# A change to a kernel

A Trainium2 kernel in raw Bass. Each change is traced through the code before it is run; then its result is given, and at the end why.

## The inputs

From the reference program:

~~~python
kernel_name = 'mk_adaln_d1_jaxref_r8_3bbc98'
_drawn_inputs = setup_inputs
def setup_inputs(seed: int=0):
    np.random.seed(seed)
    _w = jnp.asarray
    def _L0_attn_setup():
        import jax, jax.numpy as jnp
        import numpy as np
        EPS = 1e-06
        key = jax.random.key(seed)
        ks = jax.random.split(key, 8)
        b, n, d, h = (2, 256, 128, 16)
        std = 0.02
        x = jax.random.normal(ks[0], (b, n, d), jnp.float32)
        Wq = jax.random.normal(ks[1], (d, d), jnp.float32) * std
        Wk = jax.random.normal(ks[2], (d, d), jnp.float32) * std
        Wv = jax.random.normal(ks[3], (d, d), jnp.float32) * std
        Wo = jax.random.normal(ks[4], (d, d), jnp.float32) * std
        Wbet = jax.random.normal(ks[5], (d, h), jnp.float32) * std
        Wf = jax.random.normal(ks[6], (d, h), jnp.float32) * std
        norm_w = jnp.ones((d,), jnp.float32)
        return {'x': x, 'Wq': Wq, 'Wk': Wk, 'Wv': Wv, 'Wo': Wo, 'Wbet': Wbet, 'Wf': Wf, 'norm_w': norm_w}
    _L0_attn_in = _L0_attn_setup()
    def _L0_ffn_setup():
        import jax, jax.numpy as jnp
        import numpy as np
        B, S, DIM, FFN, E = (4, 256, 128, 512, 8)
        key = jax.random.key(seed)
        k0, k1, k2, k3 = jax.random.split(key, 4)
        scale = 0.02
        return {'hidden_states': jax.random.normal(k0, (B, S, DIM), jnp.float32), 'router_w': jax.random.normal(k1, (DIM, E), jnp.float32) * scale, 'router_b': jnp.zeros((E,), jnp.float32), 'w1': jax.random.normal(k2, (E, DIM, 2 * FFN), jnp.float32) * scale, 'w2': jax.random.normal(k3, (E, FFN, DIM), jnp.float32) * scale}
    _L0_ffn_in = _L0_ffn_setup()
    _L0_c = _w((lambda *s: np.random.randn(*s).astype(np.float32) * 0.05)(16, 128))
    _L0_wmod = _w((lambda *s: np.random.randn(*s).astype(np.float32) * 0.05)(128, 6 * 128) * 128 ** (-0.5))
    _d = {'L0_attn_x': _L0_attn_in['x'], 'L0_attn_Wq': _L0_attn_in['Wq'], 'L0_attn_Wk': _L0_attn_in['Wk'], 'L0_attn_Wv': _L0_attn_in['Wv'], 'L0_attn_Wo': _L0_attn_in['Wo'], 'L0_attn_Wbet': _L0_attn_in['Wbet'], 'L0_attn_Wf': _L0_attn_in['Wf'], 'L0_attn_norm_w': _L0_attn_in['norm_w'], 'L0_ffn_router_w': _L0_ffn_in['router_w'], 'L0_ffn_router_b': _L0_ffn_in['router_b'], 'L0_ffn_w1': _L0_ffn_in['w1'], 'L0_ffn_w2': _L0_ffn_in['w2'], 'L0_c': _L0_c, 'L0_wmod': _L0_wmod}
    _x0 = _d['L0_attn_x']
    _d['L0_attn_x'] = jax.random.normal(jax.random.fold_in(jax.random.key(seed), 1), (16, 256, 128), dtype=_x0.dtype)
    del _x0
    return _d
def setup_inputs(seed=0):
    import zlib
    import numpy as np
    out = dict(_drawn_inputs(seed))
    spreads = {'L0_attn_norm_w': (1.0, 0.6), 'L0_ffn_router_b': (0.0, 0.8)}
    factors = {'L0_attn_Wbet': 8.0,
     'L0_attn_Wf': 8.0,
     'L0_ffn_router_w': 8.0,
     'L0_ffn_w1': 8.0,
     'L0_ffn_w2': 8.0}
    for name, (base, spread) in spreads.items():
        noise = np.random.default_rng([zlib.crc32(name.encode()), seed]).standard_normal(out[name].shape)
        drawn = base * np.exp(spread * noise) if base else spread * noise
        out[name] = jnp.asarray(drawn.astype(out[name].dtype))
    for name, factor in factors.items():
        out[name] = (out[name] * factor).astype(out[name].dtype)
    return out
~~~

## The kernel

This version passes the check below. Parts that the changes do not touch are left out, as marked.

~~~python
from contextlib import ExitStack
import concourse.bass as bass
from concourse import mybir
F32 = mybir.dt.float32
I32 = mybir.dt.int32
U32 = mybir.dt.uint32
ALU = mybir.AluOpType
ACT = mybir.ActivationFunctionType
AX_X = mybir.AxisListType.X
P = 128
LN_EPS = 1e-5
K_EPS = 1e-12
O_EPS = 1e-6
def adaln_block(nc, x, Wq, Wk, Wv, Wo, Wbet, Wf, norm_w, router_w, router_b, w1, w2, c, wmod, out):
    B, N, D = x.shape
    H = Wbet.shape[1]
    HD = D // H
    E, _, F2 = w1.shape
    FF = F2 // 2
    FC = FF // P
    NHALF = 2
    HB = B // NHALF
    NTIME = N // P
    assert HB * H == P and N == 2 * P and D == P
    NT = HB * N // P
    PC = 2
    BB = HB // PC
# ... lines 28 to 31 left out
    GC = 4
    NG = NCH // GC
    SR = 8
    VR = 16
    KR = 2
    UR = 4
    NS = HD + C
    XR = 7
    YR = 13
    PG = NG - 2
    PREP = (3, 10)
    SOLVE = (11, 20)
    SOLVE_AT = {(2, 1): ((0, 3), (0, 2)), (3, 1): ((0, 1), (1, 3)), (4, 0): ((1, 2), (1, 1))}
    SOLVED_AT = {19: (0, 3), 20: (0, 2), 25: (0, 1), 26: (1, 3), 28: (1, 2), 29: (1, 1)}
    W_AT = (0, 2)
    Q_AT = (1, 5)
    QK_AT = (4, 6, 14, 24)
    AT_ROWS_GA = 9
    WOG_AT = {NCH // 2 + 9: (0,), NCH // 2 + 10: (1,), NCH // 2 + 11: (2, 3)}
    AT_DIAG = 15
    HC = NCH // 2
    EARLY = 2 * GC * C
    FRONT = ((0, 0), (0, 1), (1, 0), (0, 2), (0, 3), (1, 1), (1, 2), (1, 3))
    BEFORE_KEYS, BEFORE_UNITS = 5, 8
    OUT_AT = {0: (11, 11), 1: (15, 15), 2: (18, 18), 3: (23, 24), 4: (27, 29), 5: (30, 32), 6: (34, 35), 7: (36, 37),
              8: (41, 42), 9: (48, 49), 10: (51, 52), 11: (55, 56), 12: (58, 59), 13: (60, 62)}
    AT_SQUARES, AT_ROOT = HC + 5, HC + 7
    X1_AT = {HC + 13: (0,), HC + 14: (1, 2), HC + 15: (3,)}
    AT_ROWS = HC + 16
    ASKED = NTIME + NHALF + 1
    AT_SHIFT = (AT_ROWS + 2, AT_ROWS + 4)
    SHIFT_AT = {AT_ROWS + 3: (1,), AT_ROWS + 4: (3,)}
    H2_AT = {AT_ROWS + 3: (0,), AT_ROWS + 4: (1,), AT_ROWS + 5: (2,), AT_ROWS + 6: (3,)}
    AT_ROUTE, AT_SORT, AT_EXP = AT_ROWS + 5, AT_ROWS + 7, AT_ROWS + 10
    BURSTS = (0, 6, 11, NT)
    G_SCALE, G_SORT = 8, 13
    G_ATTEND, G_TURN = 9, 10
    F_ATTEND, F_ROOT, F_TURN = (3, 4), 6, (8, 10)
    SHARE = HB // 2
    F_ROUTE = F_TURN[1] + 2
    MOVE = 7
    SCAT = F_ROUTE - 2
    YIN = 12
    YACT = F_ROUTE + 1
    NF = NT + E - 1
    NFE = NF * P
    D1 = D + 1
    sorted_h = [nc.dram_tensor(f"sorted_h{s}", (NFE, D1), F32, kind="Internal").ap() for s in range(NTIME)]
    placed_y = [nc.dram_tensor(f"placed_y{s}", (NT * P + NFE, D), F32, kind="Internal").ap() for s in range(NTIME)]
    gate_h = nc.dram_tensor("gate_h", (B * D,), F32, kind="Internal").ap()
    x_t = x.rearrange("b (s p) d -> p (b s) d", p=P)
    out_t = out.rearrange("b (s p) d -> s p b d", p=P)
    with ExitStack() as ctx:
        def sb(name, shape, dt=F32):
            return ctx.enter_context(nc.sbuf_tensor(name, shape, dt))
        sems = {}
        def sem(name, h=None):
            key = name if h is None else f"{name}{h}"
            if key not in sems:
                sems[key] = ctx.enter_context(nc.semaphore(key))
            return sems[key]
        X = sb("X", [P, B * N // P, D])
        XNB = sb("XN", [P, NT, D])
        big = sb("big", [P, 12288])
        RAW = [big[:, r * 3072:(r + 1) * 3072].rearrange("p (d x t) -> p d x t", d=HD, x=3) for r in range(2)]
        TMP = big[:, 6144:7680]
        L = big[:, 7680:8192].rearrange("p (n a) -> p n a", n=SCH)
        QK = big[:, 9216:12288]
        QKV = big[:, 9216:12288].rearrange("p (r b x t) -> p r b x t", r=2, b=BB, x=3)
        W1 = big[:, 0:E * F2].rearrange("p (e f) -> p e f", e=E)
        W2 = big[:, E * F2:12288].rearrange("p (e c d) -> p e c d", e=E, c=FC)
        ph = sb("ph", [P, 2048])
        HT = ph[:, 0:1024].rearrange("p (r t) -> p r t", r=2)
        BFT = ph[:, 1024:2048].rearrange("p (r b t) -> p r b t", r=2, b=BB)
        WOG = ph[:, :].rearrange("p (b d) -> p b d", b=B)
        WP = sb("WP", [P, 3, D])
        WBF = sb("WBF", [P, H, 2])
        WBFR = sb("WBFR", [P, 2, H])
        WO = sb("WO", [P, D])
# ... lines 111 to 116 left out
        GATE = sb("GATE", [B, 2, D])
        ID = sb("ID", [P, P])
# ... lines 119 to 128 left out
        ST = [sb(f"ST{h}", [P, KR, HD, GC, HD]) for h in range(NHALF)]
# ... lines 130 to 137 left out
        yy = sb("yy", [P, NT])
        y2 = sb("y2", [P, NT])
        lg = RT[:, 0:128].rearrange("p (t e) -> p t e", t=NT)
        lm = sb("lm", [P, NT])
        lmx = sb("lmx", [P, NT])
        oh = RT[:, 128:256].rearrange("p (t e) -> p t e", t=NT)
        exc = RT[:, 512:640].rearrange("p (e t) -> p e t", e=E)
        msk = sb("msk", [P, E, NT])
        rev = sb("rev", [P, E])
        i128 = sb("i128", [P, NT])
        ij = sb("ij", [P, NF])
        one8 = sb("one8", [P, E])
        cu8 = sb("cu8", [P, E])
        cmp = sm[:, 6, 0:NF * E].rearrange("p (j e) -> p j e", j=NF)
        cmn = RT[:, 640:768].rearrange("p (e t) -> p e t", e=E)
        ex = RT[:, 768:896].rearrange("p (t e) -> p t e", t=NT)
        ZERO = sb("ZERO", [P, D])
        texf = sb("texf", [P, NF])
        PLACES = texf
        posf = sb("posf", [P, NT])
        place = sb("place", [P, 2 * NF], U32)
        maxp = [sb(f"maxp{h}", [P, NT]) for h in range(NHALF)]
        tex = [sb(f"tex{h}", [P, NF], I32) for h in range(NHALF)]
        pos = [sb(f"pos{h}", [P, NT], U32) for h in range(NHALF)]
        bank = [ctx.enter_context(nc.psum_tensor(f"bank{i}", [P, 512], F32)) for i in range(8)]
        ATT_BANKS = [[bank[i] for i in (4, 5, 0, 1)], [bank[i] for i in (4, 5, 4, 5)]]
        TURN_BANKS = [[bank[i] for i in (0, 1, 0, 1)], [bank[i] for i in (4, 5, 4, 5)]]
        BACK_BANKS = [[bank[4]] * 4, TURN_BANKS[1]]
        LG_BANK = [bank[5][:, 0:NT * E], bank[0][:, P:P + NT * E]]
        RANK_BANK = [bank[4], bank[4]]
        def staged_w(h, n):
            return bank[2 + n // GC % 2][:, h * 2 * GC * C * HD + n % GC * C * HD:][:, 0:C * HD].rearrange("p (i k) -> p i k", i=C)
        def staged_k(h, n):
            return bank[2 + n // GC % 2][:, (h * 2 + 1) * GC * C * HD + n % GC * C * HD:][:, 0:C * HD].rearrange("p (k i) -> p k i", i=C)
        block = ctx.enter_context(nc.Block())
        k1 = K_[1][:, :, :].rearrange("p t d -> p (t d)")
        WM = k1[:, 0:6 * D].rearrange("p (j f) -> p j f", j=6)
        CROW = k1[0:B, 6 * D:7 * D]
        CE = k1[0:B, 7 * D:8 * D]
        GTMP = k1[0:B, 8 * D:10 * D].rearrange("p (j d) -> p j d", j=2)
        OT = [X_[h][:, 0:P // 2, :].rearrange("p t d -> p (t d)").rearrange("p (b t) -> p b t", b=HB) for h in range(NHALF)]
        flatx = [X_[h][:, :, :].rearrange("p t d -> p (t d)") for h in range(NHALF)]
        H2 = [[flatx[h][:, HB * P + s * HB * D1:HB * P + (s + 1) * HB * D1].rearrange("p (n d) -> p n d", d=D1)
               for h in range(NHALF)] for s in range(NTIME)]
        YG = [[K_[h][:, s * P:(s + 1) * P, :].rearrange("p t d -> p (t d)").rearrange("p (n d) -> p n d", n=HB)
               for h in range(NHALF)] for s in range(NTIME)]
        OV = [[Q_[h][:, s * P:(s + 1) * P, :].rearrange("p t d -> p (t d)").rearrange("p (v t) -> p v t", v=HD)
               for h in range(NHALF)] for s in range(NTIME)]
        XG = [X[:, :, :].rearrange("p (b s) d -> p s b d", s=NTIME)[:, s, :, :] for s in range(NTIME)]
        XN1 = X_[1][:, P:2 * P, :].rearrange("p t d -> p (t d)").rearrange("p (n d) -> p n d", n=NT)
        XN = [XNB[:, :, :], XN1]
        SM = [sm, XNB[:, :, :].rearrange("p n d -> p (n d)").rearrange("p (x t) -> p x t", x=8)]
        SQO = [[XNB[:, h * HB:(h + 1) * HB, :].rearrange("p n d -> p (n d)").rearrange("p (v t) -> p t v", v=HD) for h in range(NHALF)],
               [flatx[h][:, HB * P + HB * D1:2 * HB * P + HB * D1].rearrange("p (t v) -> p t v", v=HD) for h in range(NHALF)]]
        flatq = [Q_[h][:, :, :].rearrange("p t d -> p (t d)") for h in range(NHALF)]
        XS = flatq[0][:, 0:XR * D1].rearrange("p (r d) -> p r d", r=XR)
        XST = flatq[1][:, 0:3 * P].rearrange("p (r d) -> p r d", r=3)
        YS = flatq[1][:, 3 * P:3 * P + YR * D].rearrange("p (r d) -> p r d", r=YR)
        flats = [S_[h][:, :, :, :].rearrange("p n v k -> p (n v k)") for h in range(NHALF)]
        GU = [flats[0], ST[0][:, :, :, :, :].rearrange("p r k n v -> p (r k n v)"), flats[1]]
# ... lines 198 to 206 left out
        def move_outputs(queue, s, halves, blocks=range(HB)):
            for h in halves:
                queue.wait_ge(sem(f"ov_ready{h}_", s), 1)
                if s == 0:
                    queue.wait_ge(sem("prod_ready", h), NG // 2)
                else:
                    queue.wait_ge(sem("att_ps", 0), 4)
                for b in blocks:
                    queue.dma_start(OT[h][:, b, :], OV[s][h][b * H:(b + 1) * H, :, :]).then_inc(sem(f"ot_in{h}_", s), 16)
# ... lines 216 to 247 left out
        def load_y(queue, s, q):
            if q == 0:
                for g in range((s + 1) * NF - YR, (s + 1) * NF):
                    queue.wait_ge(sem(f"ys_out{g % YR}"), 16 * (g // YR + 1))
# ... lines 252 to 342 left out
        def _(sp):
# ... lines 344 to 394 left out
            for s in range(NTIME):
                rows = sorted_h[s].rearrange("(n p) d -> p n d", p=P)
                sp.dma_start(rows[:, :, 0:D], ZERO[:, :].unsqueeze(1).broadcast_to([P, NF, D])).then_inc(sem("padded", s), 16)
                with nc.allow_non_contiguous_dma(reason="places of the padding rows"):
                    sp.dma_start(rows[:, :, D:D1], PLACES[:, :].unsqueeze(2)).then_inc(sem("padded", s), 16)
# ... lines 400 to 404 left out
            sp.dma_start(W2, w2.rearrange("e (c p) d -> p e c d", p=P)).then_inc(sem("w2_in"), 16)
            move_outputs(sp, 0, [0])
            for g in range(NTIME * NF):
# ... lines 408 to 410 left out
                if g >= XR:
                    sp.wait_ge(sem("xst_ready"), g - XR + 1)
                    sp.wait_ge(sem("place_ready"), g - XR + 1)
                sp.dma_start(XS[:, g % XR, :], sorted_h[s][j * P:(j + 1) * P, :]).then_inc(sem(f"xs_in{g % XR}"), 16)
                if g == MOVE - 1:
                    move_outputs(sp, 1, [0], range(SHARE))
                if g == MOVE:
                    move_outputs(sp, 1, [1])
                if g == NF - 2:
                    sp.wait_ge(sem("gates_out"), 16)
                    sp.wait_ge(sem("att_ps", 1), 4)
                    sp.dma_start(GB[:, :, :].rearrange("p b d -> p (b d)"),
                                 gate_h.rearrange("(a x) -> a x", a=1).broadcast_to([P, B * D])).then_inc(sem("gb_in"), 16)
# ... lines 424 to 433 left out
        def _(pe):
            pe.wait_ge(sem("const_set"), 1)
            pe.wait_ge(sem("ce_ready"), 1)
            pe.transpose(bank[0][:, 0:B], CE[:, :], ID[0:B, 0:B]).then_inc(sem("mod_ps"), 1)
# ... lines 438 to 442 left out
            for i, j in enumerate((2, 5)):
                m = pe.matmul(bank[5][0:B, i * D:(i + 1) * D], CT_[:, :], WM[:, j, :], start=True, stop=True)
            m.then_inc(sem("mod_ps"), 1)
            def turn_rows(k):
                s, h, pc = block_of(k)
                pe.wait_ge(sem("xn_ready", s), HB * h + BB * (pc + 1))
# ... lines 449 to 452 left out
                for i in range(BB):
                    m = pe.transpose(bank[(0, 7)[k % 2]][:, i * P:(i + 1) * P], XN[s][:, HB * h + BB * pc + i, :], ID[:, :])
# ... lines 455 to 470 left out
            def sum_front_squares():
                pe.wait_ge(sem("ksq"), NHALF)
                for k in range(HD):
                    m = pe.matmul(bank_vectors(1, 0)[0], ID[:, :], front_squares()[:, k, :], start=(k == 0), stop=(k == HD - 1))
# ... lines 475 to 487 left out
            def turn_weights():
# ... lines 489 to 491 left out
                pe.transpose(bank[4][:, 0:P], WO[:, :], ID[:, :])
                pe.transpose(bank[4][:, P:P + B], GATE[:, 0, :], ID[0:B, 0:B]).then_inc(sem("wo_ps"), 1)
            def weigh_columns():
# ... lines 495 to 499 left out
                for b in range(B):
# ... lines 501 to 504 left out
                    m = pe.matmul(bank[(5, 0, 1, 4)[b // 4]][:, b % 4 * D:(b % 4 + 1) * D], WO[:, :], WOG[:, b, :], start=True, stop=True)
                    if b % 4 == 3:
                        m.then_inc(sem("wo_ps"), 1)
            def sum_outputs(g, h):
# ... lines 509 to 513 left out
                for i in range(HD):
                    pe.matmul(ps, ID[:, :], prod_o[:, k % 2, i, :], start=(i == 0), stop=False, skip_group_check=True)
                for d in range(C):
                    o4 = ps.rearrange("p (n i v) -> p n i v", n=GC, i=C)[:, :, d:C, :]
                    r4 = prod_o[:, k % 2, HD + d, :].rearrange("p (n i v) -> p n i v", n=GC, i=C)[:, :, d:C, :]
                    m = pe.matmul(o4, ID[:, :], r4, start=False, stop=(d == C - 1), skip_group_check=True)
                m.then_inc(sem("o_ps"), 1)
            def sum_queries(j):
# ... lines 522 to 531 left out
                for k in range(HD):
                    m = pe.matmul(bank[7 if j == 1 else 5][:, 0:pairs], ID[:, :], query_terms(j)[:, k, :], start=(k == 0), stop=(k == HD - 1))
                m.then_inc(sem("qk_ps"), 1)
            def sum_keys(h):
# ... lines 536 to 541 left out
                for k in range(HD):
                    m = pe.matmul(bank[4][:, 0:pairs], ID[:, :], key_terms()[:, k, :], start=(k == 0), stop=(k == HD - 1))
                m.then_inc(sem("kk_ps"), 1)
            def solve(h, i):
# ... lines 546 to 550 left out
                pe.matmul(solved_sum(h, i), ID[:, :], solved_row(h, i), start=True, stop=False)
                for j in range(i):
                    m = pe.matmul(solved_sum(h, i), ID[:, :], solved_products(h, j)[:, :, i - j - 1, :], start=False, stop=(j == i - 1))
                m.then_inc(sem("solved_ps"), 1)
            def attend(s, q):
                h = q // 2
                if q % 2 == 0:
                    pe.wait_ge(sem(f"ot_in{h}_", s), 16 * HB)
# ... lines 559 to 563 left out
                for i in range(4):
                    b = 4 * q + i
                    ps = ATT_BANKS[s][q][:, i * P:(i + 1) * P]
                    m = pe.matmul(ps, OT[h][:, b % HB, :], WOG[:, b, :], start=True, stop=(s == 1))
                    if s == 0:
                        m = pe.matmul(ps, ID[:, :], XG[0][:, b, :], start=False, stop=True)
                m.then_inc(sem("att_ps", s), 1)
            def turn_rows2(k):
# ... lines 572 to 582 left out
                for i in range(4):
                    m = pe.transpose(TURN_BANKS[s][q][:, i * P:(i + 1) * P], XNB[:, 4 * q + i, :], ID[:, :])
# ... lines 585 to 592 left out
            def turn_back(k):
# ... lines 594 to 596 left out
                for i in range(4):
                    m = pe.transpose(BACK_BANKS[s][q][:, i * P:(i + 1) * P], H2T[:, k % 2, i * P:(i + 1) * P], ID[:, :])
# ... lines 599 to 606 left out
            def sum_key_squares(h):
                pe.wait_ge(sem("ksq"), NHALF + h + 1)
                pe.wait_ge(sem("beta_ready", h), 3)
                for k in range(HD):
                    m = pe.matmul(bank_vectors(h, 1)[0], ID[:, :], key_squares(h, 1)[:, k, :], start=(k == 0), stop=(k == HD - 1))
                m.then_inc(sem("norms_ps"), 1)
            def sum_output_squares(h):
                pe.wait_ge(sem("sqo"), h + 1)
                pe.wait_ge(sem("prep_done", 1), C)
                for v in range(HD):
                    m = pe.matmul(norm_sums()[:, h * P:(h + 1) * P], ID[:, :], SQO[0][h][:, :, v], start=(v == 0), stop=(v == HD - 1))
# ... lines 618 to 634 left out
                        attend(0, q)
                for h in range(NHALF):
                    sum_outputs(g, h)
                    if g == G_SCALE and h == 0:
                        for hh in range(NHALF):
                            sum_output_squares(hh)
                    for hh, i in SOLVE_AT.get((g, h), ()):
                        solve(hh, i)
                    if g == G_TURN + 1 and h == 0:
                        rank(0)
                if g == G_TURN:
                    for q in range(3):
                        turn_rows2(q)
                    weigh_experts(0)
                    turn_back(0)
                    turn_rows2(3)
                    weigh_experts(1)
                    turn_back(1)
                    for q in (2, 3):
                        weigh_experts(q)
                    for q in (2, 3):
                        turn_back(q)
            pe.wait_ge(sem("w1_in"), 16)
            pe.wait_ge(sem("w2_in"), 16)
            pe.wait_ge(sem("h2_evac"), 4)
            for h in range(NHALF):
                pe.wait_ge(sem("u_ready", h), NCH)
            G = NTIME * NF
            def turn_x(g):
                pe.wait_ge(sem(f"xs_in{g % XR}"), 16 * (g // XR + 1))
                if g >= 1:
                    pe.wait_ge(sem("xst_ready"), g)
                pe.transpose(bank[0][:, 0:P], XS[:, g % XR, 0:D], ID[:, :]).then_inc(sem("xt_ps"), 1)
            def hidden(g):
                pe.wait_ge(sem("w1_copied"), g + 1)
                if g == 1:
                    pe.wait_ge(sem("o_evac"), NG * NHALF)
                pe.wait_ge(sem("xst_ready"), g + 1)
                for k in range(2):
                    if g >= 2:
                        pe.wait_ge(sem("silu_a") if k == 0 else sem("gu_ready"), g - 1)
                    for c in range(FC):
                        f = (k * FC + c) * P
                        m = pe.matmul(bank[(1, 6)[g % 2] + k][:, c * P:(c + 1) * P], W1E[g % 2][:, f:f + P], XST[:, g % 3, :],
                                      start=True, stop=True)
                    m.then_inc(sem("h_ps"), 1)
                    if k == 0 and g + 2 < G and g + 2 not in (NF, NF + 1):
                        turn_x(g + 2)
            def second(g):
                s, j = divmod(g, NF)
                if j == 0:
                    pe.wait_ge(sem("tex_ready"), s + 1)
                expert = pe.value_load(tex[s][0:1, j:j + 1], min_val=0, max_val=E - 1)
                pe.wait_ge(sem("gu_ready"), g + 1)
                if g >= 1:
                    pe.wait_ge(sem("ys_ready"), g)
                for c in range(FC):
                    m = pe.matmul(bank[3][:, 0:D], GU[g % 3][:, c * P:(c + 1) * P], W2[:, bass.ds(expert, 1), c, :],
                                  start=(c == 0), stop=(c == FC - 1))
                m.then_inc(sem("y_ps"), 1)
            for g in range(2):
                turn_x(g)
            for g in range(G + 2):
                if g == NF:
                    for k in (2, 1):
                        second(g - k)
                    for k in range(2):
                        turn_x(g + k)
                if g < G:
                    hidden(g)
                if g >= 2 and g not in (NF, NF + 1):
                    second(g - 2)
                if g in F_ATTEND:
                    for q in (0, 1):
                        attend(1, 2 * F_ATTEND.index(g) + q)
                if g in F_TURN:
                    for q in (0, 1):
                        turn_rows2(4 + 2 * F_TURN.index(g) + q)
                if g - 1 in F_TURN:
                    for q in (0, 1):
                        weigh_experts(4 + 2 * F_TURN.index(g - 1) + q)
                        turn_back(4 + 2 * F_TURN.index(g - 1) + q)
                if g == F_ROUTE:
                    rank(1)
        @block.gpsimd
        def _(pool):
            done = [0]
            def link(ins):
# ... lines 723 to 725 left out
            pool.memset(ID[:, :], 0.0)
# ... lines 727 to 731 left out
            pool.affine_select(out=ID[:, :], in_=ID[:, :], compare_op=ALU.not_equal, fill=1.0, base=0,
# ... lines 733 to 801 left out
            def place_rows(s):
                for h in range(NHALF):
                    if s == 0:
                        pool.wait_ge(sem("prod_ready", h), NG // 2 + 1)
                    else:
                        pool.wait_ge(sem("root_in"), ASKED)
                    link(pool.iota(H2[s][h][:, :, D:D1], [[P, HB], [0, 1]], base=h * HB * P, channel_multiplier=1,
                                   allow_small_or_imprecise_dtypes=True))
            def sort_rows(s, burst):
                first, end = BURSTS[burst:burst + 2]
                if burst == 0:
                    pool.wait_ge(sem("pos_ready"), s + 1)
                    pool.wait_ge(sem("h2_evac"), 4 * (s + 1))
                    pool.wait_ge(sem("padded", s), 32)
                else:
                    pool.wait_ge(sem("scattered", s), 16 * first)
                for t in range(first, end):
                    pool.indirect_dma_start(sorted_h[s], bass.IndirectOffsetOnAxis(ap=pos[s][:, t:t + 1], axis=0),
                                            H2[s][t // HB][:, t % HB, :], None).then_inc(sem("scattered", s), 16)
            first, rest = slice(0, EARLY), slice(EARLY, P)
            for k in range(NHALF * PC):
                pool.wait_ge(sem("proj_evac"), part(k, 3))
                for i in range(BB):
                    move_gates(pool, k, i)
                if k == PC:
                    weigh_values(0, 0)
            weigh_keys(0, 0)
            decay_keys(0, 0, first)
            pool.wait_ge(sem("prep_done", 0), 1)
            weigh_values(1, 0)
            weigh_keys(1, 0)
            decay_keys(1, 0, first)
            decay_keys(0, 0, rest)
            multiply_queries(0, 0)
            decay_keys(1, 0, rest)
            multiply_queries(1, 0)
            for h in range(NHALF):
                weigh_values(h, 1)
                decay_queries(h, 0)
            for g in range(PG):
                for h in range(NHALF):
                    make_products(pool, g, h)
                    if g == G_SORT:
                        if h == 0:
                            place_rows(0)
                        sort_rows(0, h)
                if g == G_SORT:
                    sort_rows(0, 2)
                if g in W_AT:
                    h = W_AT.index(g)
                    multiply_keys(h)
                    weigh_keys(h, 1)
                    multiply_queries(h, 1)
                    decay_keys(h, 1)
                if g in Q_AT:
                    decay_queries(Q_AT.index(g), 1)
                if g == G_SCALE:
                    pool.wait_ge(sem("roots_ready"), 2 * NHALF + NTIME + 1)
                    for h in range(NHALF):
                        scale_outputs(pool, 0, h)
                    move_outputs(pool, 0, [1])
                if g == G_TURN:
                    pool.wait_ge(sem("x1_ready", 0), 4)
                    pool.wait_ge(sem("roots_ready"), 2 * NHALF + NTIME + 2)
                    for t in range(NT // 2, NT):
                        pool.tensor_scalar(XNB[:, t, :], XG[0][:, t, :], mv[:, t, 0:1], yy[:, t:t + 1], ALU.subtract, ALU.mult)\
                            .then_inc(sem("xn2_pool"), 1)
            for g in range(NTIME * NF):
                pool.wait_ge(sem("ys_ready"), g + 1)
                pool.wait_ge(sem("place_ready"), g + 1)
                pool.indirect_dma_start(placed_y[g // NF], bass.IndirectOffsetOnAxis(ap=place[:, g:g + 1], axis=0),
                                        YS[:, g % YR, :], None).then_inc(sem(f"ys_out{g % YR}"), 16)
                if g == 0:
                    place_rows(1)
                if g == SCAT:
                    for burst in range(len(BURSTS) - 1):
                        sort_rows(1, burst)
                    pool.wait_ge(sem("scattered", 1), 16 * NT)
                if g in (SCAT + 5, SCAT + 10):
                    pool.wait_ge(sem(f"ys_out{g % YR}"), 16 * (g // YR + 1))
        @block.scalar
        def _(act):
            act.wait_ge(sem("c_in"), 16)
            act.activation(CE[:, :], CROW[:, :], ACT.Silu).then_inc(sem("ce_ready"), 1)
            act.wait_ge(sem("mod_ps"), 1)
            act.activation(CT_[:, :], bank[0][:, 0:B], ACT.Copy).then_inc(sem("mod_ready"), 1)
            act.wait_ge(sem("mod_ps"), 2)
            m4 = bank[1][:, 0:4 * B].rearrange("p (j b) -> p j b", j=4)
            act.activation(MOD[:, :, :], m4, ACT.Copy).then_inc(sem("mod_ready"), 1)
            act.wait_ge(sem("mod_ready"), 2)
            for j in (1, 3):
                act.activation(MOD[:, j, :], MOD[:, j, :], ACT.Identity, bias=1.0).then_inc(sem("mod_ready"), 1)
            asked = [0]
            def root(half, src, eps, sums=None, count=1):
                if sums is None:
                    asked[0] += 1
                    act.wait_ge(sem("root_in"), asked[0])
# ... lines 899 to 901 left out
            def shift(k):
# ... lines 903 to 908 left out
                for i in range(BB):
                    b = h * HB + BB * pc + i
                    act.activation(HT[:, k % 2, i * P:(i + 1) * P], bank[(0, 7)[k % 2]][:, i * P:(i + 1) * P], ACT.Identity,
                                   scale=MOD[:, 1, b:b + 1], bias=MOD[:, 0, b:b + 1]).then_inc(sem("ht_evac"), 1)
            def evacuate_part(k, i):
                act.wait_ge(sem("proj_ps"), part(k, i))
                if i < 3:
                    act.activation(QKV[:, k % 2, :, i, :], bank[1 + i][:, :].rearrange("p (b t) -> p b t", b=BB), ACT.Copy if i == 1 else ACT.Silu)\
                        .then_inc(sem("proj_evac"), 1)
                else:
                    act.activation(BFT[0:2 * H, k % 2, :, :], bank[4][0:2 * H, :].rearrange("p (b t) -> p b t", b=BB), ACT.Copy)\
# ... lines 920 to 935 left out
            def gates(h, s):
# ... lines 937 to 942 left out
                act.activation(beta, beta, ACT.Copy, scale=2.0).then_inc(sem("beta_ready", h), 1)
                if s == 1:
                    act.activation(bank_vectors(h, 1)[3], slice_vectors(h, s)[1], ACT.Copy).then_inc(sem("beta_ready", h), 1)
            def copy_queries(h, s):
                landed(act, s, h)
                act.activation(slice_rows(Q_[h], s), RAW[h][:, :, 2, :].rearrange("p d t -> p t d"), ACT.Copy).then_inc(sem("q_raw", h), 1)
# ... lines 949 to 977 left out
            def query_evac(j):
                act.wait_ge(sem("qk_ps"), j + 1)
                for d, ps in enumerate(query_sums(j)):
                    last = act.activation(query_rows(j, d), ps, ACT.Copy)
                last.then_inc(sem("qk_evac"), 1)
            def ubar(h, n):
# ... lines 984 to 987 left out
                act.activation(p1[h][:, n % UR:n % UR + 2, :, :, HD],
                               X_[h][:, n * C:(n + 2) * C, 0:HD].rearrange("p (n i) v -> p n v i", n=2), ACT.Copy)\
                    .then_inc(sem("ubar_in", h), 1)
            def stage(h, g):
# ... lines 992 to 998 left out
                act.activation(side[:, 0:GC * C * HD].rearrange("p (t k) -> p t k", k=HD), X_[h][:, t, HD:2 * HD], ACT.Copy)\
# ... lines 1000 to 1003 left out
                act.activation(side[:, GC * C * HD:2 * GC * C * HD].rearrange("p (n k i) -> p n k i", n=GC, k=HD),
                               keys[:, t, :].rearrange("p (n i) k -> p n k i", n=GC), ACT.Copy).then_inc(sem("staged"), 1)
            def decay(h, n):
                act.wait_ge(sem("s_ready", h), n + 1)
                act.activation(p2[h][:, :, :, C], S_[h][:, n % SR, :, :], ACT.Copy, scale=GAM[h][:, n:n + 1])\
                    .then_inc(sem("state_in", h), 1)
            def keep_states(g, h):
# ... lines 1011 to 1019 left out
                act.activation(dst.rearrange("p k n v -> p n v k"), S_[h][:, n:n + GC, :, :], ACT.Copy).then_inc(sem("kept", h), 1)
            def keep_weights(h):
# ... lines 1022 to 1024 left out
                for d in range(C):
                    src = PD[h][:, d, PG * GC * C:].rearrange("p (n i) -> p n i", i=C)[:, :, d:C]
                    last = act.activation(rows[:, d, :].rearrange("p (n i) -> p n i", i=C)[:, :, d:C], src, ACT.Copy)
                last.then_inc(sem("weights_in"), 1)
            def out_group(g, h):
# ... lines 1030 to 1032 left out
                act.activation(K_[h][:, g * GC * C:(g + 1) * GC * C, :],
                               bank[6 + k % 2][:, 0:GC * C * HD].rearrange("p (t v) -> p t v", v=HD), ACT.Copy)\
# ... lines 1035 to 1044 left out
            def copy_x1(q):
                act.wait_ge(sem("att_ps", 0), q + 1)
                act.activation(XG[0][:, 4 * q:4 * q + 4, :], ATT_BANKS[0][q][:, :].rearrange("p (n d) -> p n d", n=4), ACT.Copy)\
# ... lines 1048 to 1060 left out
            def rows(k):
# ... lines 1062 to 1065 left out
                act.activation(H2[s][q // 2][:, q % 2 * 4:q % 2 * 4 + 4, 0:D], BACK_BANKS[s][q][:, :].rearrange("p (n d) -> p n d", n=4), ACT.Copy)\
# ... lines 1067 to 1079 left out
            def solved(h, i):
                act.wait_ge(sem("solved_ps"), (C - 1) * h + C - i)
                act.activation(solved_row(h, i), solved_sum(h, i), ACT.Copy).then_inc(sem("prep_done", h), 1)
            def evacuate_weights():
                act.wait_ge(sem("wo_ps"), 1)
                act.activation(WO[:, :], bank[4][:, 0:P], ACT.Copy).then_inc(sem("wo_turned"), 1)
                act.activation(GCOL[:, :], bank[4][:, P:P + B], ACT.Copy).then_inc(sem("wo_turned"), 1)
            def spread_gates(b):
# ... lines 1088 to 1090 left out
                act.activation(WOG[:, b, :], ID[:, :], ACT.Copy, scale=GCOL[:, b:b + 1]).then_inc(sem("gate_diag"), 1)
            def scale_columns(q):
                act.wait_ge(sem("wo_ps"), q + 2)
                act.activation(WOG[:, 4 * q:4 * q + 4, :], bank[(5, 0, 1, 4)[q]][:, :].rearrange("p (n d) -> p n d", n=4), ACT.Copy,
                               scale=NW[:, 0:1]).then_inc(sem("wo_turned"), 1)
            for n in range(NCH):
# ... lines 1097 to 1102 left out
                if AT_ROWS < n <= AT_ROWS + 2:
                    scale_rows(n - AT_ROWS - 1)
# ... lines 1105 to 1143 left out
                if n == AT_ROWS:
                    root(yy[:, :], mv[:, :, 1], LN_EPS)
                for q in X1_AT.get(n, ()):
                    copy_x1(q)
                if n == AT_EXP:
                    exponentials(0)
                    for h in range(NHALF):
                        keep_weights(h)
            G = NTIME * NF
            def silu(g):
                act.wait_ge(sem("h_ps"), 2 * g + 1)
                if g >= 3:
                    act.wait_ge(sem("y_ps"), g - 2)
                act.activation(GU[g % 3], bank[(1, 6)[g % 2]][:, :], ACT.Silu).then_inc(sem("silu_a"), 1)
            def copy_w1(g):
                s, j = divmod(g, NF)
                if g == 0:
                    act.wait_ge(sem("w1_in"), 16)
                if j == 0:
                    act.wait_ge(sem("tex_ready"), s + 1)
                if g >= 2:
                    act.wait_ge(sem("h_ps"), 2 * (g - 1))
                else:
                    act.wait_ge(sem("u_ready", g), NCH)
                expert = act.value_load(tex[s][0:1, j:j + 1], min_val=0, max_val=E - 1)
                act.activation(W1E[g % 2].unsqueeze(1), W1[:, bass.ds(expert, 1), :], ACT.Copy).then_inc(sem("w1_copied"), 1)
            def ys(g):
                act.wait_ge(sem("y_ps"), g + 1)
                if g >= YR:
                    act.wait_ge(sem(f"ys_out{g % YR}"), 16 * (g // YR))
                act.activation(YS[:, g % YR, :], bank[3][:, 0:D], ACT.Copy).then_inc(sem("ys_ready"), 1)
            for h in range(NHALF):
                out_group(NG - 2, h)
            for h in range(NHALF):
                copy_w1(h)
            for h in range(NHALF):
                out_group(NG - 1, h)
                squares(1, h)
            root(sm[:, 4, :], sm[:, 2, :], O_EPS)
            for g in range(G):
                if g - 2 in F_TURN:
                    for q in (0, 1):
                        rows(4 + 2 * F_TURN.index(g - 2) + q)
                silu(g)
                if g == 1:
                    move_outputs(act, 1, [0], range(SHARE, HB))
                if g + 2 < G:
                    copy_w1(g + 2)
                if 2 <= g < YACT + 2:
                    ys(g - 2)
                if g == F_ROOT:
                    root(yy[:, :], mv[:, :, 1], LN_EPS)
                if g == NF - 1:
                    exponentials(1)
        @block.vector
        def _(dve):
            done = [0]
            def link(ins):
                done[0] += 1
                ins.then_inc(sem("dve_link"), 1)
                dve.wait_ge(sem("dve_link"), done[0])
            def settle(ins):
                done[0] += 1
                count = done[0]
                ins.then_inc(sem("dve_link"), 1)
                yield
                dve.wait_ge(sem("dve_link"), count)
            def now(work):
                for _ in work:
                    pass
            roots, asked = [0], [0]
            def ask_root(ins):
                roots[0] += 1
                asked[0] += 1
                count = asked[0]
                ins.then_inc(sem("root_in"), 1)
# ... lines 1220 to 1258 left out
            g2 = bank[5][0:B, 0:2 * D].rearrange("p (j d) -> p j d", j=2)
# ... lines 1260 to 1504 left out
            def slots(count):
                for _ in range(count):
                    yield
# ... lines 1508 to 1512 left out
                yield from after_chunk(SOLVE[0])
                for d in range(1, C):
                    yield from key_products(0, 1, d)
                yield from after_chunk(SOLVE[0] + 1)
                yield from invert(0)
                yield from multiply_solved(0)
                yield from unit_keys(1, 1)
                yield
                yield from decay_factors(1, 1)
                yield from after_chunk(SOLVE[1])
                for d in range(1, C):
                    yield from key_products(1, 1, d)
                yield from invert(1)
                yield from multiply_solved(1)
            def first_slice_rows():
                yield from after_chunk(AT_ROOT)
                roots[0] += 1
                yield from rsqrt(norm_sums(), O_EPS, sm[:, 4, :], sm[:, 4, :], bank[4][:, 2 * P:4 * P])
                for n, parts in X1_AT.items():
                    yield from after_chunk(n)
                    for q in parts:
                        yield from stats2(q)
                yield from variances()
                yield from slots(3)
                yield from rsqrt(mv[:, :, 1], LN_EPS, yy[:, :], yy[:, :], y2[:, :])
                shifts()
                yield from after_chunk(AT_SHIFT[0] - 1)
                yield from slots(NHALF * 2)
                shift2(0)
                yield from after_chunk(AT_SHIFT[1] - 1)
                yield
                shift2(2)
                yield from after_chunk(AT_ROUTE - 1)
                yield from slots(3)
                yield from logits(0)
                yield from route(0)
                yield from after_chunk(AT_SORT - 1)
                yield from slots(2)
                yield from sort(0)
                yield from sorted_places(0)
                yield from tiles_experts(0)
            def between():
                yield from second_preparation()
                yield from first_slice_rows()
            other = between()
            for n in range(NCH):
                for step in (from_state, sum_u, outer, next_state):
                    if step in (outer, next_state) and n == NCH - 1:
                        continue
                    for h in range(NHALF):
                        step(h, n)
                        next(other, None)
                chunk[0] = n
                for h in range(NHALF):
                    if n == PG * GC + GC + 1 + h:
                        make_products(dve, PG, h)
            now(other)
            for h in range(NHALF):
                make_products(dve, NG - 1, h)
            G = NTIME * NF
            def xst(g):
                dve.wait_ge(sem("xt_ps"), g + 1)
                if g >= 3:
                    dve.wait_ge(sem("h_ps"), 2 * (g - 2))
                dve.tensor_copy(XST[:, g % 3, :], bank[0][:, 0:P]).then_inc(sem("xst_ready"), 1)
                dve.wait_ge(sem(f"xs_in{g % XR}"), 16 * (g // XR + 1))
                dve.tensor_copy(place[:, g:g + 1], XS[:, g % XR, D:D1]).then_inc(sem("place_ready"), 1)
            def gate_u(g):
                dve.wait_ge(sem("silu_a"), g + 1)
                dve.wait_ge(sem("h_ps"), 2 * g + 2)
                dve.tensor_tensor(GU[g % 3], GU[g % 3], bank[(2, 7)[g % 2]][:, :], ALU.mult)\
                    .then_inc(sem("gu_ready"), 1)
            def ys(g):
                dve.wait_ge(sem("y_ps"), g + 1)
                if g >= YR:
                    dve.wait_ge(sem(f"ys_out{g % YR}"), 16 * (g // YR))
                dve.tensor_copy(YS[:, g % YR, :], bank[3][:, 0:D]).then_inc(sem("ys_ready"), 1)
            def finish(s, q):
                if s == 0 and q == 0:
                    dve.wait_ge(sem("gb_in"), 16)
                dve.wait_ge(sem(f"y_in{q}"), 16 * (s + 1))
                yg = YG[s][q // 2]
                if s == 0:
                    for b in range(4 * q, 4 * q + 4):
                        last = dve.scalar_tensor_tensor(out=yg[:, b % HB, :], in0=yg[:, b % HB, :], scalar=maxp[s][:, b:b + 1],
                                                        in1=GB[:, b, :], op0=ALU.mult, op1=ALU.mult)
                else:
                    y4 = yg[:, q % 2 * 4:q % 2 * 4 + 4, :]
                    last = dve.tensor_tensor(y4, y4, GB[:, 4 * q:4 * q + 4, :], ALU.mult)
                link(last)
                xr = XG[s][:, 4 * q:4 * q + 4, :]
                dve.tensor_tensor(xr, xr, yg[:, q % 2 * 4:q % 2 * 4 + 4, :], ALU.add).then_inc(sem("out_ready"), 1)
            now(sums_of_squares(0))
            xst(0)
            now(sums_of_squares(1))
            xst(1)
            for g in range(G + 3):
                if g == NF:
                    for k in (3, 2, 1):
                        ys(g - k)
                    for k in range(2):
                        xst(g + k)
                elif g >= YACT + 3 and g not in (NF + 1, NF + 2):
                    if g == YACT + 3:
                        dve.wait_ge(sem("ys_ready"), YACT)
                    ys(g - 3)
                if g + 2 < G and g + 2 not in (NF, NF + 1):
# ... lines 1620 to 1685 left out
~~~

## The check

Each version is built for the chip and then run in the instruction-level simulator with its race detector on. The run must end, and the outputs must be finite and agree with the reference within bounds. A version can fail by a data race, a semaphore race, a deadlock, NaN or inf, wrong values, a read of memory that it has not written, or a refusal by the build. The simulator fills memory that was never written with NaN and refuses most reads of bytes that still belong to an earlier tile.

## Change 1, to the kernel above

~~~diff
--- before.py
+++ after.py
@@ -72,6 +72,7 @@
     MOVE = 7
     SCAT = F_ROUTE - 2
     YIN = 12
+    YP = 4
     YACT = F_ROUTE + 1
     NF = NT + E - 1
     NFE = NF * P
@@ -165,6 +166,8 @@
         BACK_BANKS = [[bank[4]] * 4, TURN_BANKS[1]]
         LG_BANK = [bank[5][:, 0:NT * E], bank[0][:, P:P + NT * E]]
         RANK_BANK = [bank[4], bank[4]]
+        TURNED = [bank[0][:, 0:P], bank[0][:, 2 * P:3 * P]]
+        RESULTS = [bank[3][:, i * D:(i + 1) * D] for i in range(YP)]
         def staged_w(h, n):
             return bank[2 + n // GC % 2][:, h * 2 * GC * C * HD + n % GC * C * HD:][:, 0:C * HD].rearrange("p (i k) -> p i k", i=C)
         def staged_k(h, n):
@@ -662,9 +665,9 @@
             G = NTIME * NF
             def turn_x(g):
                 pe.wait_ge(sem(f"xs_in{g % XR}"), 16 * (g // XR + 1))
-                if g >= 1:
-                    pe.wait_ge(sem("xst_ready"), g)
-                pe.transpose(bank[0][:, 0:P], XS[:, g % XR, 0:D], ID[:, :]).then_inc(sem("xt_ps"), 1)
+                if g >= 2:
+                    pe.wait_ge(sem("xst_ready"), g - 1)
+                pe.transpose(TURNED[g % 2], XS[:, g % XR, 0:D], ID[:, :]).then_inc(sem("xt_ps"), 1)
             def hidden(g):
                 pe.wait_ge(sem("w1_copied"), g + 1)
                 if g == 1:
@@ -686,10 +689,10 @@
                     pe.wait_ge(sem("tex_ready"), s + 1)
                 expert = pe.value_load(tex[s][0:1, j:j + 1], min_val=0, max_val=E - 1)
                 pe.wait_ge(sem("gu_ready"), g + 1)
-                if g >= 1:
-                    pe.wait_ge(sem("ys_ready"), g)
+                if g >= YP:
+                    pe.wait_ge(sem("ys_ready"), g - YP + 1)
                 for c in range(FC):
-                    m = pe.matmul(bank[3][:, 0:D], GU[g % 3][:, c * P:(c + 1) * P], W2[:, bass.ds(expert, 1), c, :],
+                    m = pe.matmul(RESULTS[g % YP], GU[g % 3][:, c * P:(c + 1) * P], W2[:, bass.ds(expert, 1), c, :],
                                   start=(c == 0), stop=(c == FC - 1))
                 m.then_inc(sem("y_ps"), 1)
             for g in range(2):
@@ -866,6 +869,7 @@
                     for t in range(NT // 2, NT):
                         pool.tensor_scalar(XNB[:, t, :], XG[0][:, t, :], mv[:, t, 0:1], yy[:, t:t + 1], ALU.subtract, ALU.mult)\
                             .then_inc(sem("xn2_pool"), 1)
+            move_outputs(pool, 1, [0], range(SHARE, HB))
             for g in range(NTIME * NF):
                 pool.wait_ge(sem("ys_ready"), g + 1)
                 pool.wait_ge(sem("place_ready"), g + 1)
@@ -1171,7 +1175,7 @@
                 act.wait_ge(sem("y_ps"), g + 1)
                 if g >= YR:
                     act.wait_ge(sem(f"ys_out{g % YR}"), 16 * (g // YR))
-                act.activation(YS[:, g % YR, :], bank[3][:, 0:D], ACT.Copy).then_inc(sem("ys_ready"), 1)
+                act.activation(YS[:, g % YR, :], RESULTS[g % YP], ACT.Copy).then_inc(sem("ys_ready"), 1)
             for h in range(NHALF):
                 out_group(NG - 2, h)
             for h in range(NHALF):
@@ -1185,8 +1189,6 @@
                     for q in (0, 1):
                         rows(4 + 2 * F_TURN.index(g - 2) + q)
                 silu(g)
-                if g == 1:
-                    move_outputs(act, 1, [0], range(SHARE, HB))
                 if g + 2 < G:
                     copy_w1(g + 2)
                 if 2 <= g < YACT + 2:
@@ -1574,7 +1576,7 @@
                 dve.wait_ge(sem("xt_ps"), g + 1)
                 if g >= 3:
                     dve.wait_ge(sem("h_ps"), 2 * (g - 2))
-                dve.tensor_copy(XST[:, g % 3, :], bank[0][:, 0:P]).then_inc(sem("xst_ready"), 1)
+                dve.tensor_copy(XST[:, g % 3, :], TURNED[g % 2]).then_inc(sem("xst_ready"), 1)
                 dve.wait_ge(sem(f"xs_in{g % XR}"), 16 * (g // XR + 1))
                 dve.tensor_copy(place[:, g:g + 1], XS[:, g % XR, D:D1]).then_inc(sem("place_ready"), 1)
             def gate_u(g):
@@ -1586,7 +1588,7 @@
                 dve.wait_ge(sem("y_ps"), g + 1)
                 if g >= YR:
                     dve.wait_ge(sem(f"ys_out{g % YR}"), 16 * (g // YR))
-                dve.tensor_copy(YS[:, g % YR, :], bank[3][:, 0:D]).then_inc(sem("ys_ready"), 1)
+                dve.tensor_copy(YS[:, g % YR, :], RESULTS[g % YP]).then_inc(sem("ys_ready"), 1)
             def finish(s, q):
                 if s == 0 and q == 0:
                     dve.wait_ge(sem("gb_in"), 16)
~~~

### Trace

1. The diff, hunk by hunk.
 - `YP = 4` is a new constant.
 - `TURNED` is two 128-column views of bank 0 (columns 0:128 and 256:384). `RESULTS` is four 128-column views that fill bank 3.
 - `turn_x` writes `TURNED[g % 2]` and waits for `xst_ready` at g-1 from g=2 on.
 - `second` writes `RESULTS[g % YP]` and waits for `ys_ready` at g-3 from g=4 on.
 - `move_outputs(pool, 1, [0], range(SHARE, HB))` is added on gpsimd before the scatter loop. The same call leaves the scalar loop at g == 1.
 - Scalar `ys`, vector `ys` and `xst` read the new views.

2. Sizes and legality. Four views of 128 fp32 are 512 columns, which is exactly one 2 KiB bank. `TURNED[1]` ends at column 384. TensorE still writes PSUM and ScalarE and VectorE still read it. The moved call touches only `OV` and `OT`, both in SBUF. The operands are legal and no allocation grows.

3. Does the weaker `turn_x` wait still protect its slot? At g=0 and g=1 the two slots differ and no wait is needed between them. At g=2 the slot is `TURNED[0]`, last read by `xst(0)`, and the wait is `xst_ready` ≥ 1. At g=14 the wait is 13, which covers `xst(12)`, the earlier reader of the slot. At the slice change NF = 16+8-1 = 23: `hidden(21)` and `hidden(22)` skip their transposes, and at g=23 PE issues `turn_x(23)` with wait 22 (`xst(21)` done) and `turn_x(24)` with wait 23 (`xst(22)` done). The last, g=45, waits for 44, which covers `xst(43)`. `xst(g)` waits for `xt_ps` at g+1 and reads `TURNED[g % 2]`, the same parity. The slot is closed by `pe.wait_ge(sem("xst_ready"), g - 1)`.

4. Does anything else live in bank 0 columns 256:384? Earlier it held `ATT_BANKS[0]`, `TURN_BANKS[0]` and the weight columns. Before the first transposes PE waits for `h2_evac` at 4, so the slice-0 rows have gone through shift and turn-back, and for `u_ready` of both halves at NCH, so that bank's earlier contents have been consumed. Slice 1 attends and turns in banks 4 and 5. Its logits are `bank[0][:, P:P + NT * E]`, columns 128:256, which the two slots straddle. Whether an unprinted helper uses those columns as scratch is not visible.

5. Does the weaker `second` wait protect bank 3? g=0 to 3 fill four different views. g=4 returns to view 0 and waits for `ys_ready` ≥ 1, so `ys(0)` has read it. g=16 waits for 13: that covers `ys(12)`, the last scalar one. g=45 waits for 42, which covers `ys(41)`, the earlier reader of view 1. The scalar engine does `ys` 0 to 12 (`2 <= g < YACT + 2`, YACT=13). The vector engine first waits for `ys_ready` ≥ 13 and then starts at 13, so the counts stay in tile order across the two engines. The slot lookup `RESULTS[g % YP]` is the same in writer and both readers.

6. Bank 3 columns 128:512 are new to this phase. They held the staged weights and keys of odd groups: h=0 in 0:256, h=1 in 256:512. PE waits for `u_ready` of both halves at NCH before the expert tiles. The last `sum_u` comes after the last `from_state`, and after the last `outer` and `next_state`, which stop at NCH-2. The vector queue is strict FIFO, so those staged operands are finished before `second(1)` overwrites 128:256.

7. Do the accumulation flags interfere? A `start=True` clears written-bits over the whole bank and quadrants. PE issues the FC matmuls of one `second` consecutively and ends the group before the next begins. Completed views keep their data, because only bits are cleared. Transposes in bank 0 accumulate nothing. No open group is broken.

8. Can PE now write one bank while another engine reads a different quarter of it? Yes: `second(g+1)` need not wait for `ys(g)`, and `turn_x(g+1)` need not wait for `xst(g)`. The Trainium skill's PSUM page says such overlap collides on the chip even at disjoint columns. This is a genuine exposure. The starting kernel offers a comparison: slice-1 logits sit in bank 0 beside the transposes. A vector logits read lies between two `xst` calls, and the printed waits of `turn_x` (`xs_in`, and `xst_ready` of the previous tile) do not by themselves name it. That version completes the check with this layout, although `weigh_experts` and `logits` are partly unprinted. So byte-disjoint sharing of a bank seems to be accepted, but this is an inference, and the exposure remains the main risk.

9. The moved DMA: can gpsimd stall for ever? It waits for `ov_ready0_1` ≥ 1 and `att_ps0` ≥ 4. The second count comes from `attend(0, q)`, inside the PE group loop, ahead of the expert loop. The producer of the first is unprinted; the printed gpsimd and scalar code scales slice 0 only, which leaves the vector stream. That stream has no visible need for a slice-0 scatter early on: `ys` consults `ys_out` only from g=13. PE blocks at `attend(1, 0)` at g=3 for `ot_in0_1` ≥ 128, which needs this DMA, and its inputs are requested before that. Scalar `root(sm[:, 4, :], ...)` runs before its loop. No cycle appears.

10. Counts for `ot_in0_1`: SP brings 4 blocks at g=6 and gpsimd brings blocks 4 to 7, in all 8 × 16 = 128, the only value waited for. SP issues loads ahead as far as g=6 without an `xst_ready` wait (XR=7), so its share is not behind PE.

11. Did scalar program order protect something that the move lost? The destination is `OT[0]` blocks 4:8, whose last readers are `attend(0, 0)` and `attend(0, 1)`. The retained `att_ps0` ≥ 4 covers both. The source is `OV[1][0]`, in the second half of `Q_[0]`; `XS` takes only 7 × 129 = 903 of the first 1024 floats. SP performs the other four blocks under the same two waits, with no scalar order. The call closes on its own waits.

12. Later gpsimd work: scatters start after the four DMAs are issued, and `place_rows(1)` and `sort_rows(1, ...)` keep their waits. `YS` slots 0 to 12 need no reuse before g=13, so a late start costs only time.

13. Forecast. Slots, counts and values close. The riskiest access is PE writing one quarter of bank 3 or bank 0 during a read of another quarter. Its bytes are protected by `ys_ready` at g-3 and `xst_ready` at g-1, but its bank is not. If the detector counts that overlap, a data race comes first. The layout already accepted in bank 0 favours a pass.

Verdict before the run: it passes the check (chance of passing: 71 in 100).

### Result

The version failed with a data race.

~~~text
PsumBankConflict: PSUM bank conflict (core 0): DVE READ(bank0) and the earlier PE WRITE(bank0) both use PSUM bank 0, partitions 0-31, and nothing orders them: the earlier instruction is PE instruction #663 and engine DVE is only synchronized with PE instructions through #662.
Prior Instruction I-1227 :  PE Matmult wait:S[xs_in1]>=16 out=[dt.float32@bank0_set+256:[[512, 128], [1, 128]]] in=[dt.float32@ID_set:[[128, 128], [1, 128]], dt.float32@Q0_set+129:[[2048, 128], [1, 128]]] start_tensor_calc=True stop_tensor_calc=True is_transpose=True tile_size=(128, 128) tile_position=(0, 0)  update:S[xt_ps]++1
Current Instruction I-8289 : DVE TensorCopy wait:S[xt_ps]>=1 out=[dt.float32@Q1_set:[[2048, 128], [1, 128]]] in=[dt.float32@bank0_set:[[512, 128], [1, 128]]]  update:S[xst_ready]++1
~~~

## Why change 1 failed

Another version passed the same check. Against the failing version (the hunks that bear on the fault; 6 others are left out):

~~~diff
--- before.py
+++ after.py
@@ -166,8 +165,6 @@
         BACK_BANKS = [[bank[4]] * 4, TURN_BANKS[1]]
         LG_BANK = [bank[5][:, 0:NT * E], bank[0][:, P:P + NT * E]]
         RANK_BANK = [bank[4], bank[4]]
-        TURNED = [bank[0][:, 0:P], bank[0][:, 2 * P:3 * P]]
-        RESULTS = [bank[3][:, i * D:(i + 1) * D] for i in range(YP)]
         def staged_w(h, n):
             return bank[2 + n // GC % 2][:, h * 2 * GC * C * HD + n % GC * C * HD:][:, 0:C * HD].rearrange("p (i k) -> p i k", i=C)
         def staged_k(h, n):
@@ -665,9 +662,9 @@
             G = NTIME * NF
             def turn_x(g):
                 pe.wait_ge(sem(f"xs_in{g % XR}"), 16 * (g // XR + 1))
-                if g >= 2:
-                    pe.wait_ge(sem("xst_ready"), g - 1)
-                pe.transpose(TURNED[g % 2], XS[:, g % XR, 0:D], ID[:, :]).then_inc(sem("xt_ps"), 1)
+                if g >= 1:
+                    pe.wait_ge(sem("xst_ready"), g)
+                pe.transpose(bank[0][:, 0:P], XS[:, g % XR, 0:D], ID[:, :]).then_inc(sem("xt_ps"), 1)
             def hidden(g):
                 pe.wait_ge(sem("w1_copied"), g + 1)
                 if g == 1:
@@ -689,10 +686,10 @@
                     pe.wait_ge(sem("tex_ready"), s + 1)
                 expert = pe.value_load(tex[s][0:1, j:j + 1], min_val=0, max_val=E - 1)
                 pe.wait_ge(sem("gu_ready"), g + 1)
-                if g >= YP:
-                    pe.wait_ge(sem("ys_ready"), g - YP + 1)
+                if g >= 1:
+                    pe.wait_ge(sem("ys_ready"), g)
                 for c in range(FC):
-                    m = pe.matmul(RESULTS[g % YP], GU[g % 3][:, c * P:(c + 1) * P], W2[:, bass.ds(expert, 1), c, :],
+                    m = pe.matmul(bank[3][:, 0:D], GU[g % 3][:, c * P:(c + 1) * P], W2[:, bass.ds(expert, 1), c, :],
                                   start=(c == 0), stop=(c == FC - 1))
                 m.then_inc(sem("y_ps"), 1)
             for g in range(2):
@@ -1175,7 +1171,7 @@
                 act.wait_ge(sem("y_ps"), g + 1)
                 if g >= YR:
                     act.wait_ge(sem(f"ys_out{g % YR}"), 16 * (g // YR))
-                act.activation(YS[:, g % YR, :], RESULTS[g % YP], ACT.Copy).then_inc(sem("ys_ready"), 1)
+                act.activation(YS[:, g % YR, :], bank[3][:, 0:D], ACT.Copy).then_inc(sem("ys_ready"), 1)
             for h in range(NHALF):
                 out_group(NG - 2, h)
             for h in range(NHALF):
@@ -1576,7 +1574,7 @@
                 dve.wait_ge(sem("xt_ps"), g + 1)
                 if g >= 3:
                     dve.wait_ge(sem("h_ps"), 2 * (g - 2))
-                dve.tensor_copy(XST[:, g % 3, :], TURNED[g % 2]).then_inc(sem("xst_ready"), 1)
+                dve.tensor_copy(XST[:, g % 3, :], bank[0][:, 0:P]).then_inc(sem("xst_ready"), 1)
                 dve.wait_ge(sem(f"xs_in{g % XR}"), 16 * (g // XR + 1))
                 dve.tensor_copy(place[:, g:g + 1], XS[:, g % XR, D:D1]).then_inc(sem("place_ready"), 1)
             def gate_u(g):
@@ -1588,7 +1586,7 @@
                 dve.wait_ge(sem("y_ps"), g + 1)
                 if g >= YR:
                     dve.wait_ge(sem(f"ys_out{g % YR}"), 16 * (g // YR))
-                dve.tensor_copy(YS[:, g % YR, :], RESULTS[g % YP]).then_inc(sem("ys_ready"), 1)
+                dve.tensor_copy(YS[:, g % YR, :], bank[3][:, 0:D]).then_inc(sem("ys_ready"), 1)
             def finish(s, q):
                 if s == 0 and q == 0:
                     dve.wait_ge(sem("gb_in"), 16)
~~~

The message names PE's transpose into `bank0_set+256`, waiting on `xs_in1`, which is `turn_x(1)`, against DVE's copy out of `bank0_set` waiting `xt_ps` ≥ 1, which is `xst(0)`. `TURNED` puts both tiles in bank 0, at columns 0:128 and 256:384. With `if g >= 2`, `turn_x(1)` waits only for its load. Once `turn_x(0)` (#662) raises `xt_ps` to 1, `xst(0)` may read while #663 writes. `xt_ps` at 1 orders DVE after #662 only, which is what the message says.

The deciding rule is in the message and on the Trainium skill's PSUM page: two engines may not use one bank and 32-partition quadrant at once, even at different columns.

The repair drops `TURNED`, and `turn_x` again waits for `xst_ready` ≥ g from g=1, so each transpose follows the previous copy. That is a cure. `RESULTS` likely has the same fault in bank 3 (not run): `second(1)` no longer waits for `ys(0)`, which the scalar engine performs. The passing version restores `pe.wait_ge(sem("ys_ready"), g)` and one view, so it lacks this.

A run on the chip would be harmed: that page reports `PSUM_COLLISION`, status 1004 and mostly wrong data for colliding readers whenever the accesses overlap.

The trace in hindsight. Step 8 held the answer and went wrong in weighing it. It cited the skill rule on disjoint columns, then inferred that "byte-disjoint sharing of a bank seems to be accepted" from the slice-1 logits in `LG_BANK`. Sharing a bank is allowed when accesses are ordered; that the earlier version passes shows order there, not tolerance of a conflict. The lines that order the logits read are left out, so they could support no inference.

Step 3 was false at "no wait is needed between them": g=0 and g=1 differ in columns but not in bank. The old `if g >= 1: pe.wait_ge(sem("xst_ready"), g)` serialised every transpose with the previous read, and the diff removes exactly that. Step 5 made the same byte-only test for bank 3. Its slot counts, and those of step 3, recount correctly. Step 13 then ranked a race it had met below a pass. The DMA findings of steps 9 to 12 were not reached by the run. Step 11 has a harmless slip: blocks 4:8 of `OT[0]` are read by `attend(0, 1)` alone, since `attend(0, 0)` takes blocks 0 to 3; the wait for `att_ps0` ≥ 4 covers it either way.

To carry over. When a change splits one PSUM bank into rotating column views and relaxes the wait between writer and reader, check order by bank and quadrant, since disjoint columns do not separate TensorE from a reading engine.
